# A change to a kernel

A Trainium2 kernel in raw Bass. Each change is traced through the code before it is run; then its result is given, and at the end why.

## The inputs

From the reference program:

~~~python
kernel_name = 'mk_xattn_ffn_d1_seqx_r4_57d4df'
~~~

The reference program's inputs, by name, type and shape:

~~~text
x: float32 [16, 112, 256]
ctx_1024: float32 [16, 375, 256]
mask_BxS2_ik0: int32 [16, 375]
L0_xattn_Wq: float32 [256, 256]
L0_xattn_bq: float32 [256]
L0_xattn_Wk: float32 [256, 256]
L0_xattn_bk: float32 [256]
L0_xattn_Wv: float32 [256, 256]
L0_xattn_bv: float32 [256]
L0_xattn_Wo: float32 [256, 256]
L0_xattn_bo: float32 [256]
L0_ffn_router_w: float32 [256, 8]
L0_ffn_w1: float32 [8, 256, 512]
L0_ffn_w2: float32 [8, 512, 256]
~~~

## The kernel

This version passes the check below. Parts that the changes do not touch are left out, as marked.

~~~python
from contextlib import ExitStack
import concourse.bass as bass
from concourse import mybir
F32 = mybir.dt.float32
F32R = mybir.dt.float32r
I32 = mybir.dt.int32
ALU = mybir.AluOpType
ACT = mybir.ActivationFunctionType
AX = mybir.AxisListType
P = 128
B, S, D = 16, 112, 256
C = 375
CP = C + 1
H, DK = 16, 16
E, F = 8, 512
KD = D // P
KF = F // P
KT = 3
CT = C // KT
PAIRS = H // 2
QUADS = H // 4
T = B * S
NT = T // P
GB = 4
NG = B // GB
SG = GB * S
# ... lines 27 to 31 left out
NEG = -1.0e9
NEG_HI = -1000079360.0
NEG_LO = NEG - NEG_HI
LN_EPS = 1e-5
GATE_EPS = 1e-9
# ... lines 37 to 53 stand in the diff
                     router_w, w1, w2, out):
    ctx = ExitStack()
    with ctx:
        def sem(name):
            return ctx.enter_context(nc.semaphore(name))
        base = (nc.sbuf_base + 63) // 64 * 64
        cursor = {"at": base, "top": base}
        def sb(name, shape, dt=F32):
            size = 4
            for n in shape[1:]:
                size *= n
            off = cursor["at"]
            cursor["at"] += (size + 63) // 64 * 64
            cursor["top"] = max(cursor["top"], cursor["at"])
            return nc.alloc_sbuf_tensor_at(name, shape, dt, offset=off)
        ident = sb("ident", [P, P])
        th = sb("attn_t_hi", [P, KD, T], F32R)
        tl = sb("attn_t_lo", [P, KD, T], F32R)
        wh = sb("attn_w_hi", [P, 4, KD, D], F32R)
        wl = sb("attn_w_lo", [P, 4, KD, D], F32R)
# ... lines 74 to 83 stand in the diff
        rstd = sb("rstd", [P, B])
# ... lines 85 to 100 left out
        c_raw = [sb(f"ctx_raw{p}", [P, KD, CP]) for p in range(2)]
        ch = [sb(f"ctx_hi{p}", [P, KD, CP], F32R) for p in range(2)]
# ... lines 103 to 127 stand in the diff
        hf = [sb(f"h_f32{p}", [P, KF, TG]) for p in range(2)]
# ... lines 129 to 132 left out
        rows = [sb(f"rows{p}", [P, 2, D]) for p in range(2)]
# ... lines 134 to 137 left out
        both = sb("both_experts", [P, NT + 1, E], F32R)
# ... lines 139 to 149 left out
        earlier = sb("earlier", [P, P], F32R)
# ... lines 151 to 163 left out
        w_raw = w_raw0, (sb("w1_raw1", [P, KD, F]), sb("w2_raw1", [P, KF, D]))
# ... lines 165 to 181 stand in the diff
        zeros_set, const_set, ident_set, filled = (sem(n) for n in (
            "zeros_set", "const_set", "ident_set", "filled"))
        wh_ready, wl_ready, rw_ready = (sem(n) for n in (
# ... lines 185 to 198 stand in the diff
            "ot_ready", "ott_done", "rsum_ready", "an_ready", "at_done"))
        th_ready, tl_ready = (sem(n) for n in (
            "th_ready", "tl_ready"))
        stats_ready, mom_ready, std_ready, rstd_ready, xn_ready = (sem(n) for n in (
            "stats_ready", "mom_ready", "std_ready", "rstd_ready", "xn_ready"))
        xt_done, xh_ready, xl_ready = (sem(n) for n in (
            "xt_done", "xh_ready", "xl_ready"))
        qproj_done, qf_ready, qh_ready, ql_ready = (sem(n) for n in (
# ... lines 207 to 229 left out
        def early(b, n):
            return isinstance(b.n, int) and b.n < n
        def has(b):
            return not isinstance(b.n, int) or 0 <= b.n < B
# ... lines 234 to 238 left out
        def _(sp):
# ... lines 240 to 246 left out
            def load_keep(b):
                if not early(b, 2):
# ... lines 249 to 295 stand in the diff
            def load_weight(n, w):
                sp.dma_start(wraw[n], w.rearrange("k p n -> p k n")).then_inc(aw_in[n], 16)
            def write_queries(g):
                sp.wait_ge(qh_ready, g + 1)
# ... lines 300 to 306 stand in the diff
            load_weight(0, wk_t)
            sp.wait_ge(zeros_set, 1)
            load_ctx(first)
# ... lines 310 to 355 stand in the diff
            sp.wait_ge(tri_set, 1)
# ... lines 357 to 403 left out
        def _(pool):
# ... lines 405 to 414 left out
            def ctx_low(b):
                pool.wait_ge(ch_ready, b.n + 1)
                pool.tensor_tensor(cl[b.par][:, :, :], c_raw[b.par][:, :, :], ch[b.par][:, :, :].bitcast(F32),
                                   ALU.subtract).then_inc(cl_ready, 1)
            def key_low(b):
# ... lines 420 to 436 stand in the diff
                if g >= 2:
# ... lines 438 to 447 stand in the diff
                    what, value = fills[n]
                    pool.memset(what.bitcast(F32), value).then_inc(filled, 1)
                    pool.wait_ge(filled, n + 1)
# ... lines 451 to 483 stand in the diff
            pool.memset(both[:, NT, :].bitcast(F32), 0.0)
            pool.memset(zeros[:, :], 0.0).then_inc(tri_set, 1)
            pool.wait_ge(tri_set, 1)
# ... lines 487 to 493 stand in the diff
                                   bo_b[:, :].rearrange("p (a n) -> p a n", a=1).to_broadcast([P, 2, D]),
                                   ALU.add).then_inc(xb_ready, 1)
# ... lines 496 to 526 left out
        def _(act):
# ... lines 528 to 530 left out
            def ctx_high(b):
                act.wait_ge(ctx_in[b.par], 32 * (b.turn + 1))
                if early(b, 2):
                    act.wait_ge(zeros_set, 1)
                else:
                    act.wait_ge(vproj_done, 2 * (b.n - 1))
                act.copy(ch[b.par][:, :, :], c_raw[b.par][:, :, :]).then_inc(ch_ready, 1)
            def key_high(b):
# ... lines 539 to 550 stand in the diff
                    act.wait_ge(pv_done, QUADS * b.n + j - 1)
                act.activation(pf[j % 2][:, :, :], ps[0:CT, BK_ST:BK_ST + KT, 0:4 * S], ACT.Exp).then_inc(pf_ready, 1)
            def out_copy(b):
                act.wait_ge(pv_done, QUADS * (b.n + 1))
                if not early(b, 1):
                    act.wait_ge(ott_done, b.n)
                act.copy(ot[:, :], ps[:, BK_OUT, 0:QUADS * S]).then_inc(ot_ready, 1)
# ... lines 558 to 564 left out
            def x_high(g):
# ... lines 566 to 568 left out
                act.copy(xh[g % 2][:, :, :], ps[:, 0:2, 0:SG]).then_inc(xh_ready, 1)
            def q_high(g):
                act.wait_ge(qf_ready, 2 * (g + 1))
                if g >= 2:
                    act.wait_ge(q_written[g % 2], 96)
                act.copy(qh[g % 2][:, :, :], qf[:, :, :]).then_inc(qh_ready, 1)
            first = Batch(0, 0)
# ... lines 576 to 581 stand in the diff
            key_high(first)
            x_std(1)
            ctx_high(second)
# ... lines 585 to 590 stand in the diff
            x_high(2)
            x_std(3)
            q_high(2)
# ... lines 594 to 624 stand in the diff
# ... lines 625 to 639 left out
            def silu(t):
# ... lines 641 to 644 left out
                src = ps[:, 2 * t.par:2 * t.par + 2, :].rearrange("p a (b n) -> p (a b) n", b=2)
# ... lines 646 to 679 left out
        def _(dve):
            def attn_weight_low(n):
# ... lines 682 to 741 stand in the diff
# ... lines 742 to 762 left out
            def queries(g):
                for t in range(KD):
# ... lines 765 to 767 left out
                    dve.tensor_scalar(qf[:, t, :], ps[:, (2, BK_OUT)[t], 0:SG], bq_c[:, t:t + 1], DK ** -0.5,
                                      ALU.add, ALU.mult).then_inc(qf_ready, 1)
            second, third = first.after(1), first.after(2)
# ... lines 771 to 778 stand in the diff
            normalise_x(1)
# ... lines 780 to 791 stand in the diff
# ... lines 792 to 794 left out
# ... lines 795 to 802 stand in the diff
                .then_inc(rw_ready, 1)
# ... lines 804 to 826 stand in the diff
# ... lines 827 to 867 left out
            logits, shifted, expd, picked, rest, t0, t1, second, cw = gates
# ... lines 869 to 1005 left out
        def _(pe):
# ... lines 1007 to 1025 left out
            def project_values(b, k3):
                if k3 == 0:
                    if early(b, 1):
                        pe.wait_ge(kf_ready, 2)
                    elif has(b.after(1)):
                        pe.wait_ge(kf_ready, 2 * (b.n + 2))
                    else:
                        pe.wait_ge(an_ready, b.n - 2)
                m = slice(k3 * CT, (k3 + 1) * CT)
                last = product(ps[0:CT, BK_KV + k3 // 2, D * (k3 % 2):D * (k3 % 2) + D],
                               [(c[b.par][:, k, m], w[:, 2, k, :]) for k in range(KD)
# ... lines 1037 to 1068 stand in the diff
                if j == 0:
                    pe.wait_ge(vx_ready, 2 * (b.n + 1))
                    if not early(b, 1):
                        pe.wait_ge(ot_ready, b.n)
# ... lines 1073 to 1079 stand in the diff
                pe.wait_ge(ot_ready, b.n + 1)
                if has(b.after(2)):
                    pe.wait_ge(vx_ready, 2 * (b.n + 3))
                else:
                    pe.wait_ge(an_ready, b.n)
                for j in range(QUADS):
                    last = pe.transpose(ps[0:S, BK_KV + 1, P * j:P * (j + 1)], ot[:, S * j:S * (j + 1)], ident[:, :])
                last.then_inc(ott_done, 1)
# ... lines 1088 to 1094 stand in the diff
            def turn(b):
                after, before = b.after(1), b.after(-1)
                def heads(*numbers):
                    if has(after):
                        head_scores(after, numbers)
                def scores(j):
                    if has(b):
                        quad_scores(b, j)
                def outputs(of, j):
                    if has(of):
                        quad_outputs(of, j)
                def values(k3):
                    if has(after):
                        project_values(after, k3)
                heads(0, 1)
                values(0)
                heads(2)
                outputs(before, 2)
                heads(3, 4)
                scores(0)
                heads(5)
                values(1)
                heads(6)
                outputs(before, 3)
                heads(7, 8)
                scores(1)
                heads(9)
                values(2)
                heads(10)
                outputs(b, 0)
                heads(11, 12)
                scores(2)
                heads(13)
                if has(before):
                    out_transpose(before)
                heads(14, 15)
# ... lines 1131 to 1141 stand in the diff
            def x_transpose(g):
# ... lines 1143 to 1171 left out
            for t in range(KD):
# ... lines 1173 to 1179 stand in the diff
            project_queries(3)
            head_scores(first, range(8, H))
# ... lines 1182 to 1195 stand in the diff
                    m = slice((2 * g + a) * P, (2 * g + a + 1) * P)
# ... lines 1197 to 1264 left out
            def step(t):
# ... lines 1266 to 1268 left out
                    rows_transpose(t.after(1))
# ... lines 1270 to 1277 stand in the diff
            for g in range(NTG):
# ... lines 1279 to 1294 left out
def kernel(x, ctx_1024, mask_BxS2_ik0, L0_xattn_Wq, L0_xattn_bq, L0_xattn_Wk, L0_xattn_bk, L0_xattn_Wv,
           L0_xattn_bv, L0_xattn_Wo, L0_xattn_bo, L0_ffn_router_w, L0_ffn_w1, L0_ffn_w2):
    import numpy as np
    import concourse.bacc as bacc
# ... lines 1299 to 1317 stand in the diff
        "w2": np.ascontiguousarray(np.asarray(L0_ffn_w2)).reshape(E, KF, P, D),
    }
    nc = bacc.Bacc("TRN2", target_bir_lowering=False, num_devices=1)
    args = [nc.dram_tensor(n, a.shape, mybir.dt.from_np(a.dtype), kind="ExternalInput").ap()
            for n, a in arrays.items()]
    args.append(nc.dram_tensor("out", (NT, P, D), F32, kind="ExternalOutput").ap())
# ... lines 1324 to 1326 left out
~~~

## The check

Each version is built for the chip and then run in the instruction-level simulator with its race detector on. The run must end, and the outputs must be finite and agree with the reference within bounds. A version can fail by a data race, a semaphore race, a deadlock, NaN or inf, wrong values, a read of memory that it has not written, or a refusal by the build. The simulator fills memory that was never written with NaN and refuses most reads of bytes that still belong to an earlier tile.

## Change 1, to the kernel above

~~~diff
--- before.py
+++ after.py
@@ -37,17 +37,18 @@
 PARTS = 3
 HALF = H // 2
 R_MASK, R_MAX, ROWS = 96, 98, 100
+RINGS = 3
 VC = 32
 MAGIC = 0x5f3759df
 BK_ST, BK_MAX, BK_KV, BK_OUT = 0, 3, 5, 7
 BK_AT = BK_MAX + 1
 BK_T, BK_LT, BK_L, BK_RANK, BK_Y = 6, 5, 4, 6, 4
 N_FILLS = 8
-LOOPS = (B - 6) // 2
 class Batch:
     def __init__(self, i, off):
         self.i, self.off = i, off
         self.par, self.turn, self.n = off % 2, i + off // 2, 2 * i + off
+        self.ring, self.lap = off % RINGS, off // RINGS
     def after(self, k):
         return Batch(self.i, self.off + k)
 def xattn_moe_kernel(nc, x_rows, x_tiles, ctx_t, mask, wq_t, wk_t, wv_t, wo_t, bq, bk, bv, bo,
@@ -74,10 +75,10 @@
         rw_raw = sb("router_raw", [P, KD, E])
         rwh = sb("router_hi", [P, KD, E], F32R)
         rwl = sb("router_lo", [P, KD, E], F32R)
-        bv_b = sb("bv_b", [P, D])
         bo_b = sb("bo_b", [P, D])
         bq_c = sb("bq_c", [P, KD])
         bk_c = sb("bk_c", [P, KD])
+        bv_c = sb("bv_c", [P, KD])
         stats = sb("stats", [P, B, 6])
         moments = sb("moments", [P, B, 2])
         std = sb("std", [P, B])
@@ -103,25 +104,32 @@
         cl = [sb(f"ctx_lo{p}", [P, KD, CP], F32R) for p in range(2)]
         keep = [sb(f"keep{p}", [P, CP]) for p in range(2)]
         m_all = sb("mask_all", [B, CP], I32)
-        m_rows = sb("mask_rows", [B, 3, CP], F32R)
+        m_rows = sb("mask_rows", [B, 4, CP], F32R)
+        masked = sb("masked", [B, CP])
         keep_all = sb("keep_all", [B, CP])
         kf = sb("k_f32", [P, KD, CP])
         kh = sb("k_hi", [P, KD, CP], F32R)
         kl = sb("k_lo", [P, KD, CP], F32R)
-        ks = [sb(f"k_stack{p}", [P, PAIRS, CP], F32R) for p in range(2)]
-        qs = [sb(f"q_stack{p}", [P, PAIRS, 2 * S], F32R) for p in range(2)]
+        ks = [sb(f"k_stack{p}", [P, HALF, CP], F32R) for p in range(RINGS - 1)]
+        qs = [sb(f"q_stack{p}", [P, HALF, 2 * S], F32R) for p in range(RINGS - 1)]
         vx = [sb(f"v_wide{p}", [CT, KT, H, VC]) for p in range(2)]
         pf = [sb(f"probs{p}", [CT, KT, 4 * S]) for p in range(2)]
         ot = sb("out_t", [P, QUADS * S])
         neg_max = sb("neg_max", [S, H])
-        mx_h = sb("max_hi", [H, S], F32R)
-        mx_l = sb("max_lo", [H, S], F32R)
+        mx_q = sb("max_cols", [S, 2, H], F32R)
+        mx = sb("max_rows", [2 * H, S], F32R)
         rsum = sb("rsum", [S, H])
         ah = sb("attn_rows", [S, D])
+        xr_at = cursor["at"]
         xr = sb("x_rows_sb", [S, B, D])
         qh = [sb(f"q_hi{p}", [P, KD, SG], F32R) for p in range(2)]
         ql = [sb(f"q_lo{p}", [P, KD, SG], F32R) for p in range(2)]
         qf = sb("q_f32", [P, KD, SG])
+        queries_end, cursor["at"] = cursor["at"], xr_at
+        ks.append(sb(f"k_stack{RINGS - 1}", [P, HALF, CP], F32R))
+        qs.append(sb(f"q_stack{RINGS - 1}", [P, HALF, 2 * S], F32R))
+        assert cursor["at"] <= xr_at + 4 * (B * D + KD * SG), "the last ring lies where x and the first q_hi were"
+        cursor["at"] = queries_end
         cursor["at"] = attn_start
         x2 = sb("x2", [P, NT, D])
         assert cursor["at"] <= attn_start + 6 * KD * CP * 4, "x2 lies where the context's parts were"
@@ -165,17 +173,16 @@
         w1h, w1l, w2h, w2l = zip(expert_even, expert_buffers(1))
         assert cursor["top"] <= nc.sbuf_usable_end, (cursor, nc.sbuf_usable_end)
         ps = ctx.enter_context(nc.psum_tensor("ps", [P, 8, 512], F32))
-        k_scratch = [nc.dram_tensor(f"k_scratch{p}", [KD, H // KD, PARTS, DK, CP], F32).ap() for p in range(2)]
-        mask_scratch = nc.dram_tensor("mask_scratch", [B, 2, CP], F32).ap()
+        mask_scratch = nc.dram_tensor("mask_scratch", [B, 4, CP], F32).ap()
         keep_scratch = nc.dram_tensor("keep_scratch", [B, CP], F32).ap()
-        q_scratch = nc.dram_tensor("q_scratch", [KD, H // KD, PARTS, DK, T], F32).ap()
+        q_scratch = nc.dram_tensor("q_scratch", [KD, PARTS, P, T], F32).ap()
         sorted_x = nc.dram_tensor("sorted_x", [STEPS * TG, D], F32).ap()
         sorted_y = nc.dram_tensor("sorted_y", [STEPS * TG, D], F32).ap()
         aw_in = [sem(f"aw_in{n}") for n in range(4)]
         ctx_in = [sem(f"ctx_in{p}") for p in range(2)]
-        k_written = [sem(f"k_written{p}") for p in range(2)]
-        stacked = [[sem(f"stacked{p}_{f}") for f in range(2)] for p in range(2)]
-        mx_stacked = [sem(f"mx_stacked{p}") for p in range(2)]
+        k_stacked = [sem(f"k_stacked{p}") for p in range(RINGS)]
+        q_stacked = [sem(f"q_stacked{p}") for p in range(RINGS)]
+        mx_stacked = [sem(f"mx_stacked{p}") for p in range(RINGS)]
         q_written = [sem(f"q_written{p}") for p in range(2)]
         bias_in, vo_bias_in, xr_first_in, xr_rest_in, x2_in, rw_in = (sem(n) for n in (
             "bias_in", "vo_bias_in", "xr_first_in", "xr_rest_in", "x2_in", "rw_in"))
@@ -185,14 +192,14 @@
             "wh_ready", "wl_ready", "rw_ready"))
         ch_ready, cl_ready = (sem(n) for n in ("ch_ready", "cl_ready"))
         keep_in = [sem(f"keep_in{p}") for p in range(2)]
-        mask_in, mask_pad, mask_rows_ready, mask_written = (sem(n) for n in (
-            "mask_in", "mask_pad", "mask_rows_ready", "mask_written"))
+        mask_in, mask_pad, masked_set, mask_rows_ready, mask_written = (sem(n) for n in (
+            "mask_in", "mask_pad", "masked_set", "mask_rows_ready", "mask_written"))
         kproj_done, kf_ready, kh_ready, kl_ready = (sem(n) for n in (
             "kproj_done", "kf_ready", "kh_ready", "kl_ready"))
         vproj_done, vx_ready = (sem(n) for n in (
             "vproj_done", "vx_ready"))
-        smax_done, max_read, maxt_done, mx_ready = (sem(n) for n in (
-            "smax_done", "max_read", "maxt_done", "mx_ready"))
+        smax_done, max_read, max_split, maxt_done, mx_ready = (sem(n) for n in (
+            "smax_done", "max_read", "max_split", "maxt_done", "mx_ready"))
         st_done, pf_ready, pv_done = (sem(n) for n in (
             "st_done", "pf_ready", "pv_done"))
         ot_ready, ott_done, rsum_ready, an_ready, at_done = (sem(n) for n in (
@@ -249,47 +256,41 @@
                     sp.wait_ge(kf_ready, KD * (b.n - 1))
                 sp.dma_start(keep[b.par][:, :], keep_scratch[bass.ds(b.n, 1), :].to_broadcast([P, CP]))\
                     .then_inc(keep_in[b.par], 16)
-            def write_keys(b):
-                sp.wait_ge(kh_ready, b.n + 1)
+            def stack_queries(b):
+                if not early(b, RINGS):
+                    sp.wait_ge(st_done, QUADS * (b.n - RINGS + 1))
+                if b.n >= RINGS - 1:
+                    sp.wait_ge(filled, N_FILLS)
+                for a in range(2):
+                    row = PARTS * DK * a
+                    sp.dma_start(qs[b.ring][row:row + PARTS * DK, :, S * a:S * (a + 1)].bitcast(F32),
+                                 q_scratch[a, :, :, S * b.n:S * (b.n + 1)]
+                                 .rearrange("c (d q) n -> (c d) q n", q=HALF)).then_inc(q_stacked[b.ring], 16)
+                sp.dma_start(ks[b.ring][R_MASK:ROWS, :, :].bitcast(F32),
+                             mask_scratch[b.n:b.n + 1, :, :].rearrange("a p n -> p a n")
+                             .to_broadcast([4, HALF, CP])).then_inc(q_stacked[b.ring], 16)
+            def stack_keys(b):
                 for c, src in enumerate((kh, kh, kl)):
-                    if src is kl:
-                        sp.wait_ge(kl_ready, b.n + 1)
-                    for t in range(KD):
-                        sp.dma_start(k_scratch[b.par][t, :, c, :, :], src[:, t, :].bitcast(F32))\
-                            .then_inc(k_written[b.par], 16)
-            def stack_half(b, f):
-                if not early(b, 2):
-                    sp.wait_ge(st_done, QUADS * (b.n - 2) + 2 * (f + 1))
-                sp.wait_ge(k_written[b.par], 96 * (b.turn + 1))
-                pairs = slice(f * PAIRS // 2, (f + 1) * PAIRS // 2)
-                sp.dma_start(ks[b.par][0:R_MASK, pairs, :].bitcast(F32),
-                             k_scratch[b.par][f].rearrange("(q a) c d n -> (a c d) q n", a=2))\
-                    .then_inc(stacked[b.par][f], 16)
-                for a in range(2):
-                    sp.dma_start(qs[b.par][48 * a:48 * a + 48, pairs, S * a:S * a + S].bitcast(F32),
-                                 q_scratch[f, :, :, :, bass.ds(S * b.n, S)]
-                                 .rearrange("(q a) c d n -> a (c d) q n", a=2)[a])\
-                        .then_inc(stacked[b.par][f], 16)
-                sp.dma_start(ks[b.par][R_MASK:R_MASK + 2, pairs, :].bitcast(F32),
-                             mask_scratch[bass.ds(b.n, 1), :, :].rearrange("a p n -> p a n")
-                             .to_broadcast([2, PAIRS // 2, CP])).then_inc(stacked[b.par][f], 16)
+                    if c != 1:
+                        sp.wait_ge((kh_ready, kl_ready)[c // 2], b.n + 1)
+                    for a in range(2):
+                        row = DK * (PARTS * a + c)
+                        sp.dma_start(ks[b.ring][row:row + DK, :, :].bitcast(F32), src[:, a, :].bitcast(F32))\
+                            .then_inc(k_stacked[b.ring], 16)
             def stack_max(b):
-                sp.wait_ge(mx_ready, 2 * (b.n + 1))
-                for r, src in ((0, mx_h), (1, mx_l)):
-                    sp.dma_start(qs[b.par][R_MAX + r:R_MAX + r + 1, :, :].bitcast(F32)
-                                 .rearrange("p q (a n) -> p (q a) n", a=2),
-                                 src[:, :].bitcast(F32)).then_inc(mx_stacked[b.par], 16)
+                sp.wait_ge(mx_ready, b.n + 1)
+                sp.dma_start(qs[b.ring][R_MAX:ROWS, :, :].bitcast(F32)
+                             .rearrange("p q (a n) -> p (q a) n", a=2), mx[:, :].bitcast(F32))\
+                    .then_inc(mx_stacked[b.ring], 16)
             def turn(b):
+                if has(b.after(2)):
+                    stack_queries(b.after(2))
+                    stack_keys(b.after(2))
                 if has(b.after(4)):
                     load_ctx(b.after(4))
                     load_keep(b.after(4))
-                if has(b.after(2)):
-                    write_keys(b.after(2))
-                    stack_half(b.after(2), 0)
                 if has(b.after(1)):
                     stack_max(b.after(1))
-                if has(b.after(2)):
-                    stack_half(b.after(2), 1)
             first = Batch(0, 0)
             def load_rows(group, done):
                 sp.dma_start(xr[:, group, :], x_rows[group].rearrange("b s d -> s b d")).then_inc(done, 16)
@@ -300,7 +301,7 @@
                 sp.wait_ge(ql_ready, g + 1)
                 for c, src in enumerate((qh, ql, qh)):
                     for t in range(KD):
-                        sp.dma_start(q_scratch[t, :, c, :, SG * g:SG * g + SG],
+                        sp.dma_start(q_scratch[t, c, :, SG * g:SG * g + SG],
                                      src[g % 2][:, t, :].bitcast(F32)).then_inc(q_written[g % 2], 16)
             second = first.after(1)
             sp.dma_start(m_all[:, 0:C], mask).then_inc(mask_in, 16)
@@ -310,46 +311,39 @@
             load_rows(slice(0, GB), xr_first_in)
             sp.dma_start(bk_c[:, :], bk).then_inc(bias_in, 16)
             sp.dma_start(bq_c[:, :], bq).then_inc(bias_in, 16)
+            sp.dma_start(bv_c[:, :], bv).then_inc(bias_in, 16)
             load_weight(1, wq_t)
-            sp.wait_ge(mask_rows_ready, 4)
+            sp.wait_ge(mask_rows_ready, 1)
             sp.dma_start(keep_scratch, keep_all[:, :]).then_inc(mask_written, 16)
-            sp.dma_start(mask_scratch, m_rows[:, 0:2, :].bitcast(F32)).then_inc(mask_written, 16)
+            sp.dma_start(mask_scratch, m_rows[:, :, :].bitcast(F32)).then_inc(mask_written, 16)
             load_rows(slice(GB, B), xr_rest_in)
             sp.wait_ge(mask_written, 32)
             load_keep(first)
             load_keep(second)
             load_weight(2, wv_t)
-            sp.dma_start(bv_b[:, :], bv.to_broadcast([P, D])).then_inc(vo_bias_in, 16)
             load_ctx(second)
             load_weight(3, wo_t)
             sp.dma_start(bo_b[:, :], bo.to_broadcast([P, D])).then_inc(vo_bias_in, 16)
             sp.dma_start(rw_raw[:, :, :], router_w.rearrange("k p n -> p k n")).then_inc(rw_in, 16)
-            write_keys(first)
+            stack_keys(first)
             write_queries(0)
             sp.wait_ge(q_written[0], 96)
-            sp.wait_ge(filled, 3)
-            for f in range(2):
-                stack_half(first, f)
+            sp.wait_ge(filled, 2)
+            stack_queries(first)
             load_ctx(first.after(2))
             load_keep(first.after(2))
-            write_keys(second)
+            stack_keys(second)
             write_queries(1)
             load_ctx(first.after(3))
             load_keep(first.after(3))
-            sp.wait_ge(filled, N_FILLS)
+            sp.wait_ge(filled, 6)
+            stack_queries(second)
             write_queries(2)
             write_queries(3)
-            stack_half(second, 0)
             stack_max(first)
-            stack_half(second, 1)
             for p in range(2):
                 sp.wait_ge(q_written[p], 96 * NG // 2)
-            turn(first)
-            turn(first.after(1))
-            with sp.Fori(0, LOOPS) as i:
-                for off in (2, 3):
-                    turn(Batch(i, off))
-            for b in range(2 + 2 * LOOPS, B):
+            for b in range(B):
                 turn(Batch(0, b))
             sp.wait_ge(vproj_done, 2 * B)
             sp.dma_start(x2[:, :, :], x_tiles.rearrange("n p d -> p n d")).then_inc(x2_in, 16)
@@ -420,17 +414,18 @@
                 pool.wait_ge(kh_ready, b.n + 1)
                 if not early(b, 1):
                     before = b.after(-1)
-                    pool.wait_ge(k_written[before.par], 96 * (before.turn + 1))
+                    pool.wait_ge(k_stacked[before.ring], 96 * (before.lap + 1))
                 pool.tensor_tensor(kl[:, :, :], kf[:, :, :], kh[:, :, :].bitcast(F32), ALU.subtract)\
                     .then_inc(kl_ready, 1)
             def mask_rows():
                 pool.wait_ge(mask_in, 16)
                 pool.wait_ge(mask_pad, 1)
-                for r, value in enumerate((NEG_HI, NEG_LO, -1.0)):
-                    pool.tensor_scalar(m_rows[:, r, :], m_all[:, :], 0.0, value, ALU.is_equal, ALU.mult)\
-                        .then_inc(mask_rows_ready, 1)
-                pool.wait_ge(mask_rows_ready, 3)
-                pool.tensor_scalar(keep_all[:, :], m_rows[:, 2, :].bitcast(F32), 1.0, None, ALU.add)\
+                pool.tensor_scalar(masked[:, :], m_all[:, :], 0.0, None, ALU.is_equal).then_inc(masked_set, 1)
+                pool.memset(m_rows[:, 2:4, :].bitcast(F32), 1.0)
+                pool.wait_ge(masked_set, 1)
+                for r, value in enumerate((NEG_HI, NEG_LO)):
+                    pool.tensor_scalar(m_rows[:, r, :], masked[:, :], value, None, ALU.mult)
+                pool.tensor_scalar(keep_all[:, :], masked[:, :], -1.0, 1.0, ALU.mult, ALU.add)\
                     .then_inc(mask_rows_ready, 1)
             def query_low(g):
                 pool.wait_ge(qh_ready, g + 1)
@@ -438,10 +433,9 @@
                     pool.wait_ge(q_written[g % 2], 96)
                 pool.tensor_tensor(ql[g % 2][:, :, :], qf[:, :, :], qh[g % 2][:, :, :].bitcast(F32), ALU.subtract)\
                     .then_inc(ql_ready, 1)
-            fills = [(ks[0][R_MASK:ROWS, :, :], 1.0), (qs[0][0:R_MASK, :, :], 0.0), (qs[0][R_MASK:ROWS, :, :], 1.0),
-                     (vx[0][:, :, :, DK:VC], 1.0),
-                     (ks[1][R_MASK:ROWS, :, :], 1.0), (qs[1][0:R_MASK, :, :], 0.0), (qs[1][R_MASK:ROWS, :, :], 1.0),
-                     (vx[1][:, :, :, DK:VC], 1.0)]
+            fills = [(qs[0][0:R_MASK, :, :], 0.0), (qs[0][R_MASK:ROWS, :, :], 1.0), (vx[0][:, :, :, DK:VC], 1.0),
+                     (qs[1][0:R_MASK, :, :], 0.0), (qs[1][R_MASK:ROWS, :, :], 1.0), (vx[1][:, :, :, DK:VC], 1.0),
+                     (qs[2][0:R_MASK, :, :], 0.0), (qs[2][R_MASK:ROWS, :, :], 1.0)]
             assert len(fills) == N_FILLS
             def fill(numbers):
                 for n in numbers:
@@ -451,33 +445,30 @@
             first = Batch(0, 0)
             second = first.after(1)
             mask_rows()
-            fill(range(0, 2))
             ctx_low(first)
             pool.wait_ge(cl_ready, 1)
-            fill(range(2, 4))
+            fill(range(0, 2))
             key_low(first)
             ctx_low(second)
             query_low(0)
             pool.wait_ge(ql_ready, 1)
-            fill(range(4, N_FILLS))
+            fill(range(2, 6))
             key_low(second)
             query_low(1)
             query_low(2)
             ctx_low(first.after(2))
             query_low(3)
+            for p in range(2):
+                pool.wait_ge(q_written[p], 96 * NG // 2)
+            fill(range(6, N_FILLS))
             def turn(b):
                 if has(b.after(2)):
                     key_low(b.after(2))
                 if has(b.after(3)):
                     ctx_low(b.after(3))
-            turn(first)
-            turn(first.after(1))
-            with pool.Fori(0, LOOPS) as i:
-                for off in (2, 3):
-                    turn(Batch(i, off))
-            for b in range(2 + 2 * LOOPS, B + 1):
+            for b in range(B + 1):
                 turn(Batch(0, b))
-            pool.wait_ge(tl_ready, B)
+            pool.wait_ge(tl_ready, KD * B)
             pool.memset(rph[:, :, :].bitcast(F32), 0.0)
             pool.memset(rpl[:, :, :].bitcast(F32), 0.0).then_inc(pads_set, 1)
             pool.memset(ones[:, :].bitcast(F32), 1.0)
@@ -487,7 +478,7 @@
             pool.affine_select(out=earlier[:, :], in_=ones[:, :].bitcast(F32), compare_op=ALU.is_gt, fill=0.0, base=0,
                                pattern=[[1, P]], channel_multiplier=-1).then_inc(tri_set, 1)
             pool.wait_ge(x2_in, 16)
-            pool.wait_ge(vo_bias_in, 32)
+            pool.wait_ge(vo_bias_in, 16)
             for g in range(NTG):
                 pair = slice(2 * g, 2 * g + 2)
                 pool.tensor_tensor(x2[:, pair, :], x2[:, pair, :],
@@ -539,12 +530,25 @@
                 act.wait_ge(kf_ready, 2 * (b.n + 1))
                 if not early(b, 1):
                     before = b.after(-1)
-                    act.wait_ge(k_written[before.par], 96 * (before.turn + 1))
+                    act.wait_ge(k_stacked[before.ring], 96 * (before.lap + 1))
                 act.copy(kh[:, :, :], kf[:, :, :]).then_inc(kh_ready, 1)
+            def values(b, last):
+                v = vx[b.par][:, :, :, 0:DK]
+                if not last:
+                    if not early(b, 2):
+                        act.wait_ge(pv_done, QUADS * (b.n - 1))
+                    act.wait_ge(vproj_done, 2 * b.n + 1)
+                    act.copy(v[:, 0:2, :, :], ps[0:CT, BK_KV, :].rearrange("p (k h d) -> p k h d", k=2, h=H))\
+                        .then_inc(vx_ready, 1)
+                else:
+                    act.wait_ge(vproj_done, 2 * b.n + 2)
+                    act.copy(v[:, 2, :, :], ps[0:CT, BK_KV + 1, 0:D].rearrange("p (h d) -> p h d", h=H))\
+                        .then_inc(vx_ready, 1)
             def attn_high(b):
                 act.wait_ge(at_done, b.n + 1)
-                act.copy(th[:, :, bass.ds(S * b.n, S)],
-                         ps[:, BK_AT, 0:KD * S].rearrange("p (k n) -> p k n", k=KD)).then_inc(th_ready, 1)
+                for k in range(KD):
+                    act.activation(th[:, k, S * b.n:S * (b.n + 1)], ps[:, BK_AT, S * k:S * (k + 1)], ACT.Identity,
+                                   bias=bv_c[:, k:k + 1]).then_inc(th_ready, 1)
             def exps(b, j):
                 act.wait_ge(st_done, QUADS * b.n + j + 1)
                 if not (early(b, 1) and j < 2):
@@ -576,6 +580,7 @@
             second = first.after(1)
             attn_weight(0)
             ctx_high(first)
+            act.wait_ge(bias_in, 48)
             x_std(0)
             attn_weight(1)
             x_high(0)
@@ -585,6 +590,8 @@
             attn_weight(2)
             q_high(0)
             x_high(1)
+            values(first, False)
+            values(first, True)
             x_std(2)
             key_high(second)
             q_high(1)
@@ -594,31 +601,33 @@
             x_high(3)
             ctx_high(first.after(2))
             q_high(3)
+            key_high(first.after(2))
             attn_weight(3)
             act.wait_ge(rw_in, 16)
             act.copy(rwh[:, :, :], rw_raw[:, :, :]).then_inc(rw_ready, 1)
             def turn(b):
+                after, before = b.after(1), b.after(-1)
+                if has(b.after(2)) and b.n:
+                    key_high(b.after(2))
                 if has(b):
                     exps(b, 0)
-                if has(b.after(-1)):
-                    out_copy(b.after(-1))
-                if has(b.after(2)):
-                    key_high(b.after(2))
+                if has(after):
+                    values(after, False)
+                if has(before):
+                    out_copy(before)
                 if has(b):
                     exps(b, 1)
+                if has(after):
+                    values(after, True)
+                if has(b):
+                    exps(b, 2)
                 if has(b.after(3)):
                     ctx_high(b.after(3))
+                if has(before):
+                    attn_high(before)
                 if has(b):
-                    exps(b, 2)
                     exps(b, 3)
-                if has(b.after(-1)):
-                    attn_high(b.after(-1))
-            turn(first)
-            turn(first.after(1))
-            with act.Fori(0, LOOPS) as i:
-                for off in (2, 3):
-                    turn(Batch(i, off))
-            for b in range(2 + 2 * LOOPS, B + 1):
+            for b in range(B + 1):
                 turn(Batch(0, b))
             def flat_high(g):
                 act.wait_ge(ft_done, g + 1)
@@ -682,60 +691,53 @@
                 dve.wait_ge(wh_ready, n + 1)
                 dve.tensor_tensor(wl[:, n, :, :], wraw[n], wh[:, n, :, :].bitcast(F32), ALU.subtract)\
                     .then_inc(wl_ready, 1)
-            def keys(b):
-                dve.wait_ge(keep_in[b.par], 16 * (b.turn + 1))
-                for t in range(KD):
-                    dve.wait_ge(kproj_done, 2 * b.n + t + 1)
-                    if t == 0 and not early(b, 1):
+            def keys(b, t):
+                if t == 0:
+                    dve.wait_ge(keep_in[b.par], 16 * (b.turn + 1))
+                    if not early(b, 1):
                         dve.wait_ge(kl_ready, b.n)
-                    dve.scalar_tensor_tensor(out=kf[:, t, :], in0=ps[:, BK_KV + t, 0:CP], scalar=bk_c[:, t:t + 1],
-                                             in1=keep[b.par][:, :], op0=ALU.add, op1=ALU.mult)\
-                        .then_inc(kf_ready, 1)
-            def values(b, last):
-                v = vx[b.par][:, :, :, 0:DK]
-                bias = bv_b[0:CT, :].rearrange("p (a h d) -> p a h d", a=1, h=H).to_broadcast([CT, 2, H, DK])
-                if not last:
-                    if not early(b, 2):
-                        dve.wait_ge(pv_done, QUADS * (b.n - 1))
-                    dve.wait_ge(vproj_done, 2 * b.n + 1)
-                    dve.tensor_tensor(v[:, 0:2, :, :],
-                                      ps[0:CT, BK_KV, :].rearrange("p (k h d) -> p k h d", k=2, h=H), bias, ALU.add)\
-                        .then_inc(vx_ready, 1)
-                else:
-                    dve.wait_ge(vproj_done, 2 * b.n + 2)
-                    dve.tensor_tensor(v[:, 2, :, :], ps[0:CT, BK_KV + 1, 0:D].rearrange("p (h d) -> p h d", h=H),
-                                      bias[:, 0, :, :], ALU.add).then_inc(vx_ready, 1)
+                dve.wait_ge(kproj_done, 2 * b.n + t + 1)
+                dve.scalar_tensor_tensor(out=kf[:, t, :], in0=ps[:, BK_KV + t, 0:CP], scalar=bk_c[:, t:t + 1],
+                                         in1=keep[b.par][:, :], op0=ALU.add, op1=ALU.mult).then_inc(kf_ready, 1)
             def attn_low(b):
-                dve.wait_ge(th_ready, b.n + 1)
-                col = bass.ds(S * b.n, S)
-                dve.tensor_tensor(tl[:, :, col], ps[:, BK_AT, 0:KD * S].rearrange("p (k n) -> p k n", k=KD),
-                                  th[:, :, col].bitcast(F32), ALU.subtract).then_inc(tl_ready, 1)
+                dve.wait_ge(th_ready, KD * (b.n + 1))
+                for k in range(KD):
+                    col = slice(S * b.n, S * (b.n + 1))
+                    dve.scalar_tensor_tensor(out=tl[:, k, col], in0=ps[:, BK_AT, S * k:S * (k + 1)],
+                                             scalar=bv_c[:, k:k + 1], in1=th[:, k, col].bitcast(F32),
+                                             op0=ALU.add, op1=ALU.subtract).then_inc(tl_ready, 1)
+            def maxima(b, turns):
+                for s in turns:
+                    dve.wait_ge(smax_done, H * b.n + s + 1)
+                    if s == 0 and not early(b, 1):
+                        dve.wait_ge(max_split, 2 * b.n)
+                    dve.tensor_reduce(neg_max[:, s:s + 1], ps[0:S, BK_MAX + s % 2, 0:CP], AX.X, ALU.max,
+                                      negate=True).then_inc(max_read, 1)
+            def split_max(b):
+                dve.wait_ge(max_read, H * (b.n + 1))
+                if not early(b, 1):
+                    dve.wait_ge(maxt_done, b.n)
+                dve.tensor_copy(mx_q[:, 0, :], neg_max[:, :]).then_inc(max_split, 1)
+                dve.wait_ge(max_split, 2 * b.n + 1)
+                dve.tensor_tensor(mx_q[:, 1, :], neg_max[:, :], mx_q[:, 0, :].bitcast(F32), ALU.subtract)\
+                    .then_inc(max_split, 1)
             def max_rows(b):
                 dve.wait_ge(maxt_done, b.n + 1)
                 if not early(b, 1):
                     before = b.after(-1)
-                    dve.wait_ge(mx_stacked[before.par], 32 * (before.turn + 1))
-                dve.tensor_copy(mx_h[:, :], ps[0:H, BK_MAX, 0:S]).then_inc(mx_ready, 1)
-                dve.wait_ge(mx_ready, 2 * b.n + 1)
-                dve.tensor_tensor(mx_l[:, :], ps[0:H, BK_MAX, 0:S], mx_h[:, :].bitcast(F32), ALU.subtract)\
-                    .then_inc(mx_ready, 1)
-            def maxima(b, heads):
-                for h in heads:
-                    dve.wait_ge(smax_done, H * b.n + h + 1)
-                    if h == 0 and not early(b, 1):
-                        dve.wait_ge(maxt_done, b.n)
-                    dve.tensor_reduce(neg_max[:, h:h + 1], ps[0:S, BK_MAX + h % 2, 0:CP], AX.X, ALU.max,
-                                      negate=True).then_inc(max_read, 1)
+                    dve.wait_ge(mx_stacked[before.ring], 16 * (before.lap + 1))
+                dve.tensor_copy(mx[:, :], ps[0:2 * H, BK_MAX, 0:S]).then_inc(mx_ready, 1)
             def normalise(b):
                 dve.wait_ge(ott_done, b.n + 1)
-                o = ps[0:S, BK_KV + 1, :].rearrange("p (h d) -> p h d", h=H)
-                dve.reciprocal(rsum[:, :], o[:, :, DK]).then_inc(rsum_ready, 1)
+                o = ps[0:S, BK_KV + 1, :].rearrange("p (q a d) -> p q a d", q=HALF, a=2)
+                r = rsum[:, :].rearrange("p (q a) -> p q a", a=2)
+                dve.reciprocal(r, o[:, :, :, DK]).then_inc(rsum_ready, 1)
                 dve.wait_ge(rsum_ready, b.n + 1)
                 if not early(b, 1):
                     dve.wait_ge(at_done, b.n)
-                dve.tensor_tensor(ah[:, :].rearrange("p (h d) -> p h d", h=H), o[:, :, 0:DK],
-                                  rsum[:, :].rearrange("p (h a) -> p h a", a=1).to_broadcast([S, H, DK]), ALU.mult)\
-                    .then_inc(an_ready, 1)
+                dve.tensor_tensor(ah[:, :].rearrange("p (a q d) -> p q a d", a=2, q=HALF), o[:, :, :, 0:DK],
+                                  rsum[:, :].rearrange("p (q a b) -> p q a b", a=2, b=1)
+                                  .to_broadcast([S, HALF, 2, DK]), ALU.mult).then_inc(an_ready, 1)
             first = Batch(0, 0)
             for e in range(E):
                 last = dve.memset(pos[:, :, e:e + 1], float(E - e))
@@ -771,8 +773,9 @@
             attn_weight_low(0)
             x_stats(0)
             normalise_x(0)
-            dve.wait_ge(bias_in, 32)
-            keys(first)
+            dve.wait_ge(bias_in, 48)
+            keys(first, 0)
+            keys(first, 1)
             attn_weight_low(1)
             x_low(0)
             x_stats(1)
@@ -780,12 +783,10 @@
             queries(0)
             attn_weight_low(2)
             x_low(1)
-            dve.wait_ge(vo_bias_in, 32)
-            values(first, False)
-            values(first, True)
             x_stats(2)
             normalise_x(2)
-            keys(second)
+            keys(second, 0)
+            keys(second, 1)
             queries(1)
             x_low(2)
             maxima(first, range(0, 8))
@@ -795,8 +796,10 @@
             x_low(3)
             queries(3)
             maxima(first, range(8, H))
+            split_max(first)
             max_rows(first)
-            keys(third)
+            keys(third, 0)
+            keys(third, 1)
             attn_weight_low(3)
             dve.wait_ge(rw_ready, 1)
             dve.tensor_tensor(rwl[:, :, :], rw_raw[:, :, :], rwh[:, :, :].bitcast(F32), ALU.subtract)\
@@ -804,23 +807,19 @@
             def turn(b):
                 after, before = b.after(1), b.after(-1)
                 if has(after):
-                    maxima(after, range(0, 6))
-                    values(after, False)
-                    maxima(after, range(6, 11))
-                    values(after, True)
-                    maxima(after, range(11, H))
-                    max_rows(after)
+                    maxima(after, range(H))
+                    split_max(after)
                 if has(before):
                     normalise(before)
+                if has(after):
+                    max_rows(after)
+                if has(b.after(3)):
+                    keys(b.after(3), 0)
+                if has(before):
                     attn_low(before)
                 if has(b.after(3)):
-                    keys(b.after(3))
-            turn(first)
-            turn(first.after(1))
-            with dve.Fori(0, LOOPS) as i:
-                for off in (2, 3):
-                    turn(Batch(i, off))
-            for b in range(2 + 2 * LOOPS, B + 1):
+                    keys(b.after(3), 1)
+            for b in range(B + 1):
                 turn(Batch(0, b))
             n_steps = [0]
             def step(ins):
@@ -1037,32 +1036,34 @@
                                 for w, c in ((wh, ch), (wh, cl), (wl, ch))])
                 if k3 != 0:
                     last.then_inc(vproj_done, 1)
-            def head_scores(b, heads):
-                for h in heads:
-                    if h % HALF == 0:
-                        pe.wait_ge(stacked[b.par][h // HALF], 64 * (b.turn + 1))
-                    if h >= 2:
-                        pe.wait_ge(max_read, H * b.n + h - 1)
-                    elif h == 0 and not early(b, 1):
-                        pe.wait_ge(mx_ready, 2 * b.n)
-                    elif h == 1 and not early(b, 3):
-                        pe.wait_ge(tl_ready, b.n - 2)
-                    pe.matmul(ps[0:S, BK_MAX + h % 2, 0:CP],
-                              qs[b.par][0:R_MAX, h // 2, S * (h % 2):S * (h % 2) + S],
-                              ks[b.par][0:R_MAX, h // 2, :], start=True, stop=True).then_inc(smax_done, 1)
+            def head_scores(b, turns):
+                for s in turns:
+                    if s == 0:
+                        pe.wait_ge(q_stacked[b.ring], 48 * (b.lap + 1))
+                        pe.wait_ge(k_stacked[b.ring], 96 * (b.lap + 1))
+                    if s >= 2:
+                        pe.wait_ge(max_read, H * b.n + s - 1)
+                    elif s == 0 and not early(b, 1):
+                        pe.wait_ge(mx_ready, b.n)
+                    elif s == 1 and not early(b, 3):
+                        pe.wait_ge(tl_ready, KD * (b.n - 2))
+                    a, q = s % 2, s // 2
+                    pe.matmul(ps[0:S, BK_MAX + a, 0:CP], qs[b.ring][0:R_MAX, q, S * a:S * (a + 1)],
+                              ks[b.ring][0:R_MAX, q, :], start=True, stop=True).then_inc(smax_done, 1)
             def max_transpose(b):
-                pe.wait_ge(max_read, H * (b.n + 1))
-                pe.transpose(ps[0:H, BK_MAX, 0:S], neg_max[:, :], ident[0:S, 0:S]).then_inc(maxt_done, 1)
+                pe.wait_ge(max_split, 2 * (b.n + 1))
+                pe.transpose(ps[0:2 * H, BK_MAX, 0:S], mx_q[:, :, :].rearrange("p r h -> p (r h)").bitcast(F32),
+                             ident[0:S, 0:S]).then_inc(maxt_done, 1)
             def quad_scores(b, j):
                 if j == 0:
-                    pe.wait_ge(mx_stacked[b.par], 32 * (b.turn + 1))
+                    pe.wait_ge(mx_stacked[b.ring], 16 * (b.lap + 1))
                 if not (early(b, 1) and j < 1):
                     pe.wait_ge(pf_ready, QUADS * b.n + j)
                 for k3 in range(KT):
                     for q in range(2):
                         last = pe.matmul(ps[0:CT, BK_ST + k3, 2 * S * q:2 * S * (q + 1)],
-                                         ks[b.par][0:ROWS, 2 * j + q, k3 * CT:(k3 + 1) * CT],
-                                         qs[b.par][0:ROWS, 2 * j + q, :], start=True, stop=True)
+                                         ks[b.ring][0:ROWS, 2 * j + q, k3 * CT:(k3 + 1) * CT],
+                                         qs[b.ring][0:ROWS, 2 * j + q, :], start=True, stop=True)
                 last.then_inc(st_done, 1)
             def quad_outputs(b, j):
                 pe.wait_ge(pf_ready, QUADS * b.n + j + 1)
@@ -1073,7 +1074,7 @@
                 for k3 in range(KT):
                     for i in range(4):
                         last = pe.matmul(ps[VC * i:VC * (i + 1), BK_OUT, S * j:S * (j + 1)],
-                                         vx[b.par][:, k3, 4 * j + i, :], pf[j % 2][:, k3, S * i:S * (i + 1)],
+                                         vx[b.par][:, k3, 2 * j + i // 2 + HALF * (i % 2), :], pf[j % 2][:, k3, S * i:S * (i + 1)],
                                          start=k3 == 0, stop=k3 == KT - 1, tile_position=(0, VC * i))
                 last.then_inc(pv_done, 1)
             def out_transpose(b):
@@ -1088,7 +1089,7 @@
             def attn_transpose(b):
                 pe.wait_ge(an_ready, b.n + 1)
                 if not has(b.after(2)):
-                    pe.wait_ge(tl_ready, b.n)
+                    pe.wait_ge(tl_ready, KD * b.n)
                 for k in range(KD):
                     last = pe.transpose(ps[:, BK_AT, S * k:S * (k + 1)], ah[:, k * P:(k + 1) * P], ident[0:S, 0:S])
                 last.then_inc(at_done, 1)
@@ -1131,11 +1132,11 @@
                 outputs(b, 1)
                 if has(after):
                     max_transpose(after)
-                scores(3)
                 if has(b.after(3)):
                     project_keys(b.after(3), 0)
                 if has(before):
                     attn_transpose(before)
+                scores(3)
                 if has(b.after(3)):
                     project_keys(b.after(3), 1)
             first = Batch(0, 0)
@@ -1173,7 +1174,7 @@
                 project_keys(first.after(1), t)
             project_queries(1)
             x_transpose(2)
-            pe.wait_ge(filled, 3)
+            pe.wait_ge(filled, 6)
             head_scores(first, range(0, 8))
             project_queries(2)
             x_transpose(3)
@@ -1182,14 +1183,8 @@
             max_transpose(first)
             for t in range(KD):
                 project_keys(first.after(2), t)
-            pe.wait_ge(filled, N_FILLS)
             pe.wait_ge(qf_ready, KD * NG)
-            turn(first)
-            turn(first.after(1))
-            with pe.Fori(0, LOOPS) as i:
-                for off in (2, 3):
-                    turn(Batch(i, off))
-            for b in range(2 + 2 * LOOPS, B + 1):
+            for b in range(B + 1):
                 turn(Batch(0, b))
             def project_output(g):
                 for a in range(2):
@@ -1270,8 +1265,8 @@
                 if is_step(t.after(-1)):
                     expert_out(t.after(-1))
             pe.wait_ge(wl_ready, 4)
-            pe.wait_ge(th_ready, B)
-            pe.wait_ge(tl_ready, B)
+            pe.wait_ge(th_ready, KD * B)
+            pe.wait_ge(tl_ready, KD * B)
             for g in range(NTG):
                 project_output(g)
             pe.wait_ge(padded, 2)
@@ -1299,19 +1294,24 @@
     from concourse.bass_utils import run_bass_kernel_spmd
     def halves(w):
         return np.ascontiguousarray(np.asarray(w)).reshape(KD, P, -1)
+    def by_dim(w):
+        w = np.asarray(w)
+        return np.ascontiguousarray(w.reshape(w.shape[0], KD, HALF, DK).swapaxes(2, 3)).reshape(w.shape)
+    def columns(v):
+        return np.ascontiguousarray(v.reshape(KD, P).T)
     x = np.asarray(x)
     arrays = {
         "x_rows": x,
         "x_tiles": x.reshape(NT, P, D),
         "ctx_t": np.ascontiguousarray(np.asarray(ctx_1024).transpose(2, 0, 1)).reshape(KD, P, B, C),
         "mask": np.asarray(mask_BxS2_ik0),
-        "wq_t": halves(np.asarray(L0_xattn_Wq).T),
-        "wk_t": halves(np.asarray(L0_xattn_Wk).T),
+        "wq_t": halves(by_dim(np.asarray(L0_xattn_Wq).T)),
+        "wk_t": halves(by_dim(np.asarray(L0_xattn_Wk).T)),
         "wv_t": halves(np.asarray(L0_xattn_Wv).T),
         "wo_t": halves(np.asarray(L0_xattn_Wo).T),
-        "bq": np.ascontiguousarray(np.asarray(L0_xattn_bq).reshape(KD, P).T),
-        "bk": np.ascontiguousarray(np.asarray(L0_xattn_bk).reshape(KD, P).T),
-        "bv": np.asarray(L0_xattn_bv).reshape(1, D),
+        "bq": columns(by_dim(np.asarray(L0_xattn_bq).reshape(1, D))),
+        "bk": columns(by_dim(np.asarray(L0_xattn_bk).reshape(1, D))),
+        "bv": columns(np.asarray(L0_xattn_bv)),
         "bo": np.asarray(L0_xattn_bo).reshape(1, D),
         "router_w": halves(L0_ffn_router_w),
         "w1": np.ascontiguousarray(np.asarray(L0_ffn_w1)).reshape(E, KD, P, F),
~~~

### Trace

1. The hunks in order.
- Constants: `RINGS = 3`, `ring`, `lap`; `LOOPS` goes.
- SBUF: `bv_b` becomes `bv_c`; `m_rows` has 4 rows; `masked`, `mx_q`, `mx` are new; `ks`, `qs` have three rings, the third laid over `xr` and `qh[0]`.
- DRAM and semaphores: `k_scratch` goes, `q_scratch` is reshaped, `mask_scratch` has 4 rows; `k_stacked`, `q_stacked`, `mx_stacked` are per ring; `masked_set`, `max_split` are new.
- SP: `stack_queries`, `stack_keys` (SBUF to SBUF), `stack_max`; loops unrolled.
- Pool: mask rows, fills in a new order, waits on `q_written`.
- ACT: takes over `values`; `attn_high` adds bv; `key_high` moves.
- DVE: `keys` split in two, `split_max`, one-copy `max_rows`, regrouped heads.
- PE: ring indices, new head pairing, transpose of 32 columns, `scores(3)` later.
- Host: `by_dim`, `columns`.

2. Third ring's bytes. `ks[2]` takes 8·376·4 = 12032, `qs[2]` 8·224·4 = 7168, together 19200. The bound is 4·(4096+896) = 19968, so the assert holds. `qs[2]` reaches into `qh[0]` only (16384 to 19968). The rest of the attention area grows by 1472 (`m_rows`) + 1536 (`masked`) − 320 (max buffers), and `bv` saves 960: about 1.7 KiB net. The total cannot be formed, since allocations are left out.

3. Does anything still use `xr` or `qh[0]` when ring 2 is written? Pool runs `fill(range(6, N_FILLS))` after waiting both `q_written` at 96·4/2 = 192, so all four groups' queries have landed in DRAM. Those depend on every x row and every read of `qh`. SP waits the same 192s before `turn`, and `stack_queries(2)` also waits `filled` 8. Closed by those waits.

4. Are rows 0 to 99 of each `ks` written? `stack_keys`: row = 16·(3a+c), giving 0, 16, 32, 48, 64, 80, each 16 high; the mask DMA writes 96 to 99 with HI, LO, 1, 1. For `qs`, zeros and ones come from the fills, `q_scratch` fills rows 48a to 48a+47 in column block a, and `stack_max` writes rows 98 and 99. SP waits `filled` 2, 6, 8 before batches 0, 1, 2. `vx` fills are numbers 2 and 5, covered by PE's `filled` 6. No unwritten byte.

5. Does the order of elements match? `by_dim` puts projected column d·8+q at partition p of half a, for head 8a+q. The source [128, 376] and destination [16, 8, 376] walk p = d·8+q alike. Differing ranks occur already in the old write of `src[:, t, :]` to an [8, 16, CP] view. The q read, "c (d q) n -> (c d) q n", merges because 16·8·T equals c's stride. Parts (qh, ql, qh) against (kh, kh, kl) give the three products. Partitions move only through dim 0 of each SBUF operand, as the Trainium skill's page SBUF — State Buffer requires.

6. Heads downstream. Scores use s = 2q+a. `quad_outputs` takes head 2j + i//2 + 8(i%2), with i = 2q'+a: the same head. `normalise` reads "(q a d)" and writes "(a q d)", restoring the natural order; `bv_c` uses `columns` without `by_dim`, also natural. Adding bv after division is right because the weights sum to 1. `mx` row r·16+s lands in row 98+r, block s. Values agree.

7. Mask rows. Only `masked` and `keep_all` increment; does `mask_rows_ready` 1 cover the unsignalled writes of `m_rows`? Every operand has 16 partitions, so core 0 alone holds the data, and the GPSIMD Engine Reference has a core start N+1 only after its share of N, with completion when writes landed. `keep_all` is last, so its increment covers them. `masked` is waited through `masked_set`. `keep_all` is 1 − masked.

8. Ring reuse. `stack_queries(b)` waits `st_done` 4·(n−2): at n = 3 that is 4, all of batch 0; at n = 15 it is 52, through batch 12. `stack_keys` follows on the same sequencer. `kh` and `kl` are overwritten only after `k_stacked[before.ring]` 96·(lap+1), matching 6·16. PE waits 48 (3·16), 96, and 16 per lap. The next lap's increments come after `st_done` of the previous user, so no wait can be met by the wrong batch.

9. Max path. `maxima` s = 0 waits `max_split` 2n; `split_max` waits `maxt_done` n and its own first half; PE transposes after 2(n+1). Bank 3 is reused after `mx_ready` n. For bank 4, head s = 1 waits `tl_ready` 2(n−2): at n = 3, 2, which is batch 0. `attn_transpose` follows `max_transpose`, whose wait implies every max read. At turn 15 it waits 2·14. Closed.

10. Values on ACT: banks 5 and 6 are now read by another engine. Formerly DVE order put `values` before the last maxima, so could `project_keys(b+3, 0)` overwrite bank 5 early? Its waits are left out. Where a `before` exists, `out_transpose` waits `vx_ready` 2(n+3), covering batch b+1. In turn 0 there is no `before`, but the projection's context parts come from `ctx_high(3)`, which ACT issues after both `values` of batch 1, and then `ctx_low(3)`. ACT is FIFO, so the data need alone orders it. Bank 6: `attn_transpose` waits `an_ready` before `project_keys(…, 1)`. In turn 14 values(15) waits `an_ready` 13, and turn 13 already waited `vx_ready` 30.

11. Deadlock, start-up. ACT `values(first)` needs `wl` 3 from DVE, whose earlier steps need only ACT work already issued. `key_high(2)` needs `kf_ready` 6, after `max_rows(first)`; nothing before it on DVE needs `attn_weight(3)`. `key_low(second)` needs `k_stacked[0]`, which SP issues before waiting for anything from batch 1. Pool's 192s need `write_queries(3)`, whose `ql_ready` 4 Pool gave earlier. No cycle.

12. Deadlock, turn b. ACT `key_high(b+2)` needs keys from turn b−1. `values(b+1, False)` needs `pv_done` 4b, from `outputs(before, 3)`, issued before `scores(1)`, and those need `exps(b−1, 3)`. `exps(b, 2)` needs `scores(2)`, after `values(2)` on PE. `ctx_high(b+3)` then lets `project_keys(b+3, 0)` run, then `attn_transpose`, `attn_high`, `exps(b, 3)` with `scores(3)`. `scores(3)` needs only `exps(b, 2)`. DVE: normalise needs `out_transpose`, issued before heads 14 and 15; `max_rows` follows. Turn 16 has only `before` work. No cycle.

13. Legality and counts. `attn_low` has one PSUM tensor, one SBUF tensor and a [P, 1] scalar; `attn_high` a bias pointer; Pool touches no PSUM. `bias_in` 48 is three DMAs; `vo_bias_in` 16 is `bo` alone; `th_ready` and `tl_ready` double everywhere printed.

14. No step ends in a fault. The riskiest new access is ACT's read of banks 5 and 6 against the next key projection, ordered by `vx_ready` 2(n+3) in `out_transpose` and, in turn 0, by `ctx_high(3)` coming after `values`. Remaining doubt is SBUF space and the left-out waits. The forecast is a pass.

Verdict before the run: it passes the check (chance of passing: 83 in 100).

### Result

The version passed the check. It also gave the right result on a Trainium2 chip.

## Why change 1 passed

A near version failed with a data race:

~~~text
PsumBankConflict: PSUM bank conflict (core 0): PE WRITE(ps) and the earlier PE WRITE(ps) both use PSUM bank 0, partitions 0-31, and nothing orders them: the earlier instruction is PE instruction #163 and engine PE is only synchronized with PE instructions through #160. PSUM collision: two Tensor Engine matmuls from different row tiles (stationary operands at SBUF partitions 0 and 64, tiling mode 64x128) write the same PSUM bank quadrant (partitions 0-124 and 0-124) without ordering. The PE array runs different row tiles of one tiling mode concurrently; on trn2 this is NRT error 1004 (PSUM_COLLISION) at 4 or more fp32 columns per matmul and silently wrong sums at 1-2 columns.
[cut]
~~~

From that version to this one (the hunks that bear on the fault; 10 others are left out):

~~~diff
--- before.py
+++ after.py
@@ -37,6 +37,5 @@
 PARTS = 3
 HALF = H // 2
-R_ONE, R_MASK = 48, 48
-R_MAX, ROWS = 50, 52
+R_MASK, R_MAX, ROWS = 96, 98, 100
 RINGS = 3
 VC = 32
@@ -113,10 +112,10 @@
         kl = sb("k_lo", [P, KD, CP], F32R)
         ks = [sb(f"k_stack{p}", [P, HALF, CP], F32R) for p in range(RINGS - 1)]
-        qs = [sb(f"q_stack{p}", [P, HALF, S], F32R) for p in range(RINGS)]
+        qs = [sb(f"q_stack{p}", [P, HALF, 2 * S], F32R) for p in range(RINGS - 1)]
         vx = [sb(f"v_wide{p}", [CT, KT, H, VC]) for p in range(2)]
         pf = [sb(f"probs{p}", [CT, KT, 4 * S]) for p in range(2)]
         ot = sb("out_t", [P, QUADS * S])
         neg_max = sb("neg_max", [S, H])
-        mx_q = sb("max_cols", [S, 2, 2, HALF], F32R)
+        mx_q = sb("max_cols", [S, 2, H], F32R)
         mx = sb("max_rows", [2 * H, S], F32R)
         rsum = sb("rsum", [S, H])
@@ -259,11 +260,14 @@
                 if not early(b, RINGS):
                     sp.wait_ge(st_done, QUADS * (b.n - RINGS + 1))
+                if b.n >= RINGS - 1:
+                    sp.wait_ge(filled, N_FILLS)
                 for a in range(2):
-                    sp.dma_start(qs[b.ring][64 * a:64 * a + R_ONE, :, :].bitcast(F32),
+                    row = PARTS * DK * a
+                    sp.dma_start(qs[b.ring][row:row + PARTS * DK, :, S * a:S * (a + 1)].bitcast(F32),
                                  q_scratch[a, :, :, S * b.n:S * (b.n + 1)]
                                  .rearrange("c (d q) n -> (c d) q n", q=HALF)).then_inc(q_stacked[b.ring], 16)
-                    sp.dma_start(ks[b.ring][64 * a + R_MASK:64 * a + ROWS, :, :].bitcast(F32),
-                                 mask_scratch[b.n:b.n + 1, :, :].rearrange("a p n -> p a n")
-                                 .to_broadcast([4, HALF, CP])).then_inc(q_stacked[b.ring], 16)
+                sp.dma_start(ks[b.ring][R_MASK:ROWS, :, :].bitcast(F32),
+                             mask_scratch[b.n:b.n + 1, :, :].rearrange("a p n -> p a n")
+                             .to_broadcast([4, HALF, CP])).then_inc(q_stacked[b.ring], 16)
             def stack_keys(b):
                 for c, src in enumerate((kh, kh, kl)):
@@ -271,13 +275,12 @@
                         sp.wait_ge((kh_ready, kl_ready)[c // 2], b.n + 1)
                     for a in range(2):
-                        row = 64 * a + DK * c
+                        row = DK * (PARTS * a + c)
                         sp.dma_start(ks[b.ring][row:row + DK, :, :].bitcast(F32), src[:, a, :].bitcast(F32))\
                             .then_inc(k_stacked[b.ring], 16)
             def stack_max(b):
                 sp.wait_ge(mx_ready, b.n + 1)
-                for a in range(2):
-                    row = 64 * a + R_MAX
-                    sp.dma_start(qs[b.ring][row:row + 2, :, :].bitcast(F32),
-                                 mx[H * a:H * (a + 1), :].bitcast(F32)).then_inc(mx_stacked[b.ring], 16)
+                sp.dma_start(qs[b.ring][R_MAX:ROWS, :, :].bitcast(F32)
+                             .rearrange("p q (a n) -> p (q a) n", a=2), mx[:, :].bitcast(F32))\
+                    .then_inc(mx_stacked[b.ring], 16)
             def turn(b):
                 if has(b.after(2)):
@@ -429,6 +434,7 @@
                 pool.tensor_tensor(ql[g % 2][:, :, :], qf[:, :, :], qh[g % 2][:, :, :].bitcast(F32), ALU.subtract)\
                     .then_inc(ql_ready, 1)
-            fills = [(qs[p][64 * a + 32:64 * a + 64, :, :], 1.0) for p in range(RINGS) for a in range(2)]\
-                + [(vx[p][:, :, :, DK:VC], 1.0) for p in range(2)]
+            fills = [(qs[0][0:R_MASK, :, :], 0.0), (qs[0][R_MASK:ROWS, :, :], 1.0), (vx[0][:, :, :, DK:VC], 1.0),
+                     (qs[1][0:R_MASK, :, :], 0.0), (qs[1][R_MASK:ROWS, :, :], 1.0), (vx[1][:, :, :, DK:VC], 1.0),
+                     (qs[2][0:R_MASK, :, :], 0.0), (qs[2][R_MASK:ROWS, :, :], 1.0)]
             assert len(fills) == N_FILLS
             def fill(numbers):
@@ -1041,23 +1048,21 @@
                     elif s == 1 and not early(b, 3):
                         pe.wait_ge(tl_ready, KD * (b.n - 2))
-                    rows, q = slice(64 * (s % 2), 64 * (s % 2) + R_MAX), s // 2
-                    pe.matmul(ps[0:S, BK_MAX + s % 2, 0:CP], qs[b.ring][rows, q, :], ks[b.ring][rows, q, :],
-                              start=True, stop=True).then_inc(smax_done, 1)
+                    a, q = s % 2, s // 2
+                    pe.matmul(ps[0:S, BK_MAX + a, 0:CP], qs[b.ring][0:R_MAX, q, S * a:S * (a + 1)],
+                              ks[b.ring][0:R_MAX, q, :], start=True, stop=True).then_inc(smax_done, 1)
             def max_transpose(b):
                 pe.wait_ge(max_split, 2 * (b.n + 1))
-                pe.transpose(ps[0:2 * H, BK_MAX, 0:S], mx_q[:, :, :, :].rearrange("p a r q -> p (a r q)").bitcast(F32),
+                pe.transpose(ps[0:2 * H, BK_MAX, 0:S], mx_q[:, :, :].rearrange("p r h -> p (r h)").bitcast(F32),
                              ident[0:S, 0:S]).then_inc(maxt_done, 1)
             def quad_scores(b, j):
                 if j == 0:
-                    pe.wait_ge(mx_stacked[b.ring], 32 * (b.lap + 1))
+                    pe.wait_ge(mx_stacked[b.ring], 16 * (b.lap + 1))
                 if not (early(b, 1) and j < 1):
                     pe.wait_ge(pf_ready, QUADS * b.n + j)
-                for l in range(2):
-                    for n in range(2 * KT):
-                        a, k3, q = n % 2, n % KT, 2 * j + l
-                        rows, i = slice(64 * a, 64 * a + ROWS), 2 * l + a
-                        last = pe.matmul(ps[0:CT, BK_ST + k3, S * i:S * (i + 1)],
-                                         ks[b.ring][rows, q, k3 * CT:(k3 + 1) * CT],
-                                         qs[b.ring][rows, q, :], start=True, stop=True)
+                for k3 in range(KT):
+                    for q in range(2):
+                        last = pe.matmul(ps[0:CT, BK_ST + k3, 2 * S * q:2 * S * (q + 1)],
+                                         ks[b.ring][0:ROWS, 2 * j + q, k3 * CT:(k3 + 1) * CT],
+                                         qs[b.ring][0:ROWS, 2 * j + q, :], start=True, stop=True)
                 last.then_inc(st_done, 1)
             def quad_outputs(b, j):
~~~

The rule, from a skill page (AWS's tiling guide quoted in PSUM — Partial Sum Buffer) and from the message: matmuls of different row tiles of one tiling mode must not write one PSUM bank × quadrant unordered. This version keeps one row tile. `quad_scores` reads `ks[b.ring][0:ROWS, ...]` and `qs[b.ring][0:ROWS, ...]`, 100 rows from partition 0, and `head_scores` reads `0:R_MAX`, 98 rows from partition 0. The two heads of a pair are separated instead by the zero fill of `qs` rows 0 to 95, with queries written only into the diagonal blocks.

The near version cut the stack into 52-row halves at partitions 0 and 64. Its loop, `a, k3, q = n % 2, n % KT, 2 * j + l`, sends n = 0 to bank 0 from partition 0 and n = 3 to bank 0 from partition 64, with no wait between. The message names bank 0, those two start partitions and tiling mode 64x128; which n its #163 is, is not printed, likely n = 0 of a pair. Its `head_scores` used `BK_MAX + s % 2`, so there each bank kept one row tile.

From turn 1 on, the new ACT reads of banks 5 and 6 are ordered by `out_transpose`, which waits `vx_ready` 2(n+3). In turn 0 and the start-up they lean on waits in left-out lines.

The trace in hindsight. Steps 8 to 10 and 12 carried the forecast: ring reuse (`st_done` 4 at n = 3, 52 at n = 15), the bank 4 wait, the bank 5 and 6 reads and the order within a turn all recount correctly. Step 4 sets down rows 0 to 99 of one stack, but no step asks about PE row tiles, which is where the near version broke. Step 3 (all reads of x), step 10 (the waits of `project_keys`) and step 11 (`wl` 3) lean on left-out lines. The simulator pass settles the space doubt and that those waits suffice there; the chip run gave the right result.

To carry over. When a change restacks matmul operands by partition, list the start partition and PSUM bank of each matmul in issue order, and check that no bank × quadrant receives two row tiles of one tiling mode without a wait or an explicit drain between them.
